# A change to a kernel

A Trainium2 kernel in raw Bass. Each change is traced through the code before it is run; then its result is given, and at the end why.

## The inputs

From the reference program:

~~~python
kernel_name = 'mk_adj_preln_d2_adj_r2_84d26c'
_drawn_inputs = setup_inputs
def setup_inputs(seed: int=0):
    np.random.seed(seed)
    _w = jnp.asarray
    def _rec_inputs():
        import jax
        import jax.numpy as jnp
        _gk = jax.random.key(seed)
        x = -0.0005207 + 1.001 * jax.random.normal(jax.random.fold_in(_gk, 1), (4096, 128), jnp.float32)
        _a = jax.random.bernoulli(jax.random.fold_in(_gk, 2), 0.00195312, (4096, 4096))
        _a = jnp.logical_or(_a, jnp.swapaxes(_a, -1, -2))
        _a = jnp.logical_or(_a, jnp.eye(4096, dtype=bool))
        adj = _a.astype(jnp.int32)
        return (x, adj)
    x, adj = _rec_inputs()
    def _L0_gnn_setup():
        import math
        import jax, jax.numpy as jnp
        import numpy as np
        N = 4096
        F_IN = 128
        F_OUT = 128
        key = jax.random.key(seed)
        ks = jax.random.split(key, 9)
        s = 1.0 / math.sqrt(F_IN)
        return {'x': jax.random.normal(ks[0], (N, F_IN), dtype=jnp.float32), 'adj': jax.random.randint(ks[1], (N, N), 0, 2, dtype=jnp.int32), 'Wq': jax.random.uniform(ks[2], (F_OUT, F_IN), jnp.float32, -s, s), 'bq': jax.random.uniform(ks[3], (F_OUT,), jnp.float32, -s, s), 'Wk': jax.random.uniform(ks[4], (F_OUT, F_IN), jnp.float32, -s, s), 'bk': jax.random.uniform(ks[5], (F_OUT,), jnp.float32, -s, s), 'Wv': jax.random.uniform(ks[6], (F_OUT, F_IN), jnp.float32, -s, s), 'bv': jax.random.uniform(ks[7], (F_OUT,), jnp.float32, -s, s)}
    _L0_gnn_all = _L0_gnn_setup()
    _L0_gnn_in = {k: v for k, v in _L0_gnn_all.items() if k in ('Wq', 'bq', 'Wk', 'bk', 'Wv', 'bv')}
    del _L0_gnn_all
    def _L1_gnn_setup():
        import jax, jax.numpy as jnp
        import numpy as np
        NEG_INF = -9000000000000000.0
        key = jax.random.key(seed)
        k1, k2, k3, k4 = jax.random.split(key, 4)
        N, F = (4096, 128)
        node = jax.random.normal(k1, (N, F), dtype=jnp.float32)
        adj = jax.random.randint(k2, (N, N), 0, 2, dtype=jnp.int32)
        W = jax.random.normal(k3, (F, F), dtype=jnp.float32) * (1.0 / np.sqrt(F))
        a = jax.random.normal(k4, (2 * F, 1), dtype=jnp.float32) * (1.0 / np.sqrt(F))
        return {'node': node, 'adj': adj, 'W': W, 'a': a}
    _L1_gnn_all = _L1_gnn_setup()
    _L1_gnn_in = {k: v for k, v in _L1_gnn_all.items() if k in ('W', 'a')}
    del _L1_gnn_all
    return {'x': x, 'adj': adj, 'L0_gnn_Wq': _L0_gnn_in['Wq'], 'L0_gnn_bq': _L0_gnn_in['bq'], 'L0_gnn_Wk': _L0_gnn_in['Wk'], 'L0_gnn_bk': _L0_gnn_in['bk'], 'L0_gnn_Wv': _L0_gnn_in['Wv'], 'L0_gnn_bv': _L0_gnn_in['bv'], 'L1_gnn_W': _L1_gnn_in['W'], 'L1_gnn_a': _L1_gnn_in['a']}
def setup_inputs(seed=0):
    import zlib
    import numpy as np
    out = dict(_drawn_inputs(seed))
    spreads = {}
    factors = {'L0_gnn_Wq': 5.81, 'L0_gnn_bq': 8.0, 'L0_gnn_Wk': 5.347, 'L0_gnn_bk': 8.0}
    for name, (base, spread) in spreads.items():
        noise = np.random.default_rng([zlib.crc32(name.encode()), seed]).standard_normal(out[name].shape)
        drawn = base * np.exp(spread * noise) if base else spread * noise
        out[name] = jnp.asarray(drawn.astype(out[name].dtype))
    for name, factor in factors.items():
        out[name] = (out[name] * factor).astype(out[name].dtype)
    return out
~~~

## The kernel

This version passes the check below. Parts that the changes do not touch are left out, as marked.

~~~python
from contextlib import ExitStack
import concourse.bass as bass
from concourse import mybir
DT = mybir.dt
F32, F32R, BF16, FP8, I32, U32, U16, U8 = DT.float32, DT.float32r, DT.bfloat16, DT.float8e4, DT.int32, DT.uint32, DT.uint16, DT.uint8
ALU = mybir.AluOpType
ACT = mybir.ActivationFunctionType
AX = mybir.AxisListType
N = 4096
D = 128
T = N // D
NC = T // 4
PART = 1024
NP = N // PART
NEG = -9000000000000000.0
LEAK = 0.01
EPS = 1e-5
LOWEST = -3.4028235e38
# ... lines 19 to 21 left out
class Steps:
    def __init__(self, eng, sem, base=0):
        self.eng, self.sem, self.base, self.n = eng, sem, base, 0
# ... lines 25 to 27 left out
    def wait(self):
        self.eng.wait_ge(self.sem, self.base + self.n)
# ... lines 30 to 32 left out
def wait(eng, sem, value):
    if not isinstance(value, int) or value > 0:
        eng.wait_ge(sem, value)
def low_half(words):
    return words.bitcast(BF16)[:, 0::2]
def high_half(words):
    return words.bitcast(BF16)[:, 1::2]
def norm_and_project(nc, tag, ident, eps, x_sb, stats, xc, hT, hooks, jobs, job_sems, x_in=None):
    def sem(name):
        return ctx.enter_context(nc.semaphore(f"{tag}_{name}"))
# ... lines 43 to 45 left out
    with ExitStack() as ctx:
# ... lines 47 to 56 left out
        bn, moments, root, rstd, shift = (stats[k] for k in ("bn", "moments", "root", "rstd", "shift"))
# ... lines 58 to 64 left out
        def _(act):
# ... lines 66 to 74 left out
            def normalise(c):
                act.wait_ge(inverse_ready, c + 1)
                for t in range(4 * c, 4 * c + 4):
                    last = nc.scalar.activation(xc[:, t, :], x_sb[:, t, :], ACT.Identity, bias=shift[:, t:t + 1],
                                                scale=rstd[:, t:t + 1])
                last.then_inc(h_ready, 1)
# ... lines 81 to 102 left out
        def _(dve):
            steps = Steps(dve, own)
            hook("vector", dve, steps)
            def moments_of(c):
                dve.wait_ge(x_in[c], 16)
                for t in range(4 * c, 4 * c + 4):
                    last = nc.vector.bn_stats(bn[:, t, :], x_sb[:, t, :])
                steps.do(last)
                for t in range(4 * c, 4 * c + 4):
                    last = nc.vector.bn_aggr(moments[:, t, :], bn[:, t, :])
                last.then_inc(var_ready, 1)
            def all_moments():
# ... lines 115 to 121 left out
                nc.vector.scalar_tensor_tensor(out=var, in0=var, scalar=1.0 / D, in1=root[:],
                                               op0=ALU.mult, op1=ALU.add).then_inc(var_ready, 1)
            def inverse(c):
# ... lines 125 to 127 left out
                if x_in:
                    nc.vector.scalar_tensor_tensor(out=shift[:, cs], in0=moments[:, cs, 0], scalar=-1.0, in1=rstd[:, cs],
                                                   op0=ALU.mult, op1=ALU.mult).then_inc(inverse_ready, 1)
            def normalise(c):
                for t in range(4 * c, 4 * c + 4):
                    last = nc.vector.tensor_scalar(xc[:, t, :], x_sb[:, t, :], moments[:, t, 0:1], rstd[:, t:t + 1],
                                                   ALU.subtract, ALU.mult)
                last.then_inc(h_ready, 1)
# ... lines 136 to 184 left out
def build(nc, x, adj, wq, bq, wk, bk, wv, bv, w1, a1, out):
# ... lines 186 to 189 left out
    with ExitStack() as whole:
        def sb(ctx, name, shape, dt):
            return ctx.enter_context(nc.sbuf_tensor(name, shape, dt))
        def pb(ctx, name, shape, dt=F32):
            return ctx.enter_context(nc.psum_tensor(name, shape, dt))
        def sem(name):
            return whole.enter_context(nc.semaphore(name))
        ident = sb(whole, "ident", [D, D], F32)
        ones = sb(whole, "ones", [D, D], F32)
        eps = sb(whole, "eps", [D, 1], F32)
        w_next = sb(whole, "w_next", [D, D], F32)
        wa = sb(whole, "wa", [D, 2], F32)
        wa_rep = sb(whole, "wa_rep", [D, D], F32)
        bv_rep = sb(whole, "bv_rep", [D, D], F32)
        x_sb = sb(whole, "x_sb", [D, T, D], F32)
        stats = dict(bn=sb(whole, "bn", [D, T, 6], F32), moments=sb(whole, "moments", [D, T, 2], F32),
                     root=sb(whole, "root", [D, T], F32), rstd=sb(whole, "rstd", [D, T], F32), shift=sb(whole, "shift", [D, T], F32))
        row_max = sb(whole, "row_max", [D, 4, NP], F32)
        neg_max = sb(whole, "neg_max", [D, 4], F32)
        row_sum = sb(whole, "row_sum", [D, 4, NP], F32)
        pool_gate = sb(whole, "pool_gate", [D, 5], F32)
        table_gate = sb(whole, "table_gate", [D, 3], F32)
        gate = sb(whole, "gate", [D, 4 * NP + 1], F32)
        inv_sum = sb(whole, "inv_sum", [D, 2], F32)
        const_ready, loaded, x_in = sem("const_ready"), sem("weights_loaded"), [sem(f"x_in{c}") for c in range(NC)]
        turn_done, turn_read = sem("weight_turned"), sem("turned_copied")
        extras_done, vectors_in = sem("extras_done"), sem("vectors_loaded")
        adj_in = [sem("adj_in_even"), sem("adj_in_odd")]
        words_in = [sem("words_in_even"), sem("words_in_odd")]
        def use_table(n, function):
            nc.scalar.activation(table_gate[:, n:n + 1], eps[:], function)
# ... lines 221 to 228 stand in the diff
                xc = sb(c1, "xc", [D, T, D], F32)
                hT = sb(c1, "hT", [D, N], F32)
                raw = [sb(c1, f"raw_w{i}", [D, D], F32) for i in range(3)] + [w_next]
                turned = [sb(c1, f"turned_w{i}", [D, D], F32) for i in range(4)]
                a_cols = sb(c1, "a_cols", [D, 2], F32)
                bias = sb(c1, "bias", [D, 3], F32)
                bv_row = sb(c1, "bv_row", [1, D], F32)
                pw = pb(c1, "pw", [D, 512])
                def load_x(sp):
                    for c in range(NC):
                        sp.dma_start(x_sb[:, 4 * c:4 * c + 4, :].rearrange("p (g k) f -> p g k f", k=2), x_tiles[c]).then_inc(x_in[c], 16)
                    sp.wait_ge(loaded, 16 * len(weights))
                    for b in range(2):
                        sp.dma_start(adj_sb[b][:], adj_tiles[0, b // 2, b % 2]).then_inc(adj_in[b], 16)
                def constants(pool):
                    pool.memset(eps[:], EPS).then_inc(const_ready, 1)
                    pool.memset(ident[:], 0.0).then_inc(const_ready, 1)
                    pool.wait_ge(const_ready, 2)
                    pool.affine_select(out=ident[:], in_=ident[:], compare_op=ALU.not_equal, fill=1.0, base=0,
                                       pattern=[[-1, D]], channel_multiplier=1).then_inc(const_ready, 1)
                    pool.memset(ones[:], 1.0).then_inc(const_ready, 1)
                    for dst, src in vectors:
                        pool.dma_start(dst, src).then_inc(vectors_in, 16)
# ... lines 252 to 254 left out
                           (bv_row[:], bv.rearrange("(o f) -> o f", o=1)),
                           (a_cols[:, 0:1], a1[0:D, :]), (a_cols[:, 1:2], a1[D:2 * D, :])]
                def load_weights(act):
                    act.wait_ge(const_ready, 1)
                    use_table(0, ACT.Sqrt)
                    for dst, src in weights:
                        act.dma_start(dst, src).then_inc(loaded, 16)
# ... lines 262 to 267 stand in the diff
                        nc.vector.tensor_copy(turned[i][:], pw[:, D * i:D * i + D]).then_inc(turn_read, 1)
                def constants_in(pe):
                    pe.wait_ge(const_ready, 4)
                def turn_weights(pe):
                    pe.wait_ge(loaded, 16 * len(weights))
                    for i in range(4):
                        last = nc.tensor.transpose(pw[:, D * i:D * i + D], raw[i][:], ident[:])
# ... lines 275 to 280 left out
                def copy_extras(dve, steps):
                    dve.wait_ge(extras_done, 1)
                    steps.do(nc.vector.tensor_copy(wa[:], pw[:, 0:2]))
                    nc.vector.tensor_copy(bv_rep[:], pw[:, D:2 * D])
                    nc.vector.tensor_scalar(wa_rep[:], ident[:], 0.0, wa[:, 0:1], ALU.mult, ALU.add)
                def cols(c):
                    return slice(512 * c, 512 * c + 512)
                def by_tile(ps):
# ... lines 289 to 299 stand in the diff
                    return nc.scalar.activation(k_hi[:, cols(c)], ps[:], ACT.Identity, bias=bias[:, 1:2])
                def k_low(ps, c):
                    return nc.vector.scalar_tensor_tensor(out=k_lo[:, cols(c)], in0=ps[:], scalar=bias[:, 1:2],
                                                          in1=k_hi[:, cols(c)].bitcast(F32), op0=ALU.add, op1=ALU.subtract)
                def v_product(ps, c):
                    for b in range(4):
# ... lines 306 to 308 left out
                def v_high(ps, c):
                    return nc.scalar.activation(v_parts[:, 4 * c:4 * c + 4, 0, :], by_tile(ps), ACT.Copy)
                def v_low(ps, c):
                    return nc.vector.tensor_tensor(v_parts[:, 4 * c:4 * c + 4, 1, :], by_tile(ps),
                                                   v_parts[:, 4 * c:4 * c + 4, 0, :], ALU.subtract)
                norm_and_project(nc, "first", ident, eps, x_sb, stats, xc, hT,
# ... lines 315 to 329 stand in the diff
            STEPS = 3
# ... lines 331 to 357 stand in the diff
                        wait(sp, bytes_ready, 4 * c + b - 1)
                        sp.dma_start(adj_sb[b % 2][:], adj_tiles[c, b // 2, b % 2]).then_inc(adj_in[b % 2], 16)
# ... lines 360 to 399 stand in the diff
                        steps.do(nc.gpsimd.tensor_tensor(att_exp[:], att_exp[:], ones[:], ALU.subtract))
# ... lines 401 to 441 stand in the diff
                        nc.scalar.activation(att_neg[:], att[:], ACT.Relu, scale=-1.0).then_inc(att_cut, 1)
                        nc.scalar.activation(att_pos[:], att[:], ACT.Relu)
                        act.wait_ge(att_cut, s + 1)
                        nc.scalar.activation(att_exp[:], att_neg[:], ACT.Exp, scale=-1.0).then_inc(att_exp_ready, 1)
                    copy_q(0, 0)
# ... lines 447 to 509 stand in the diff
                    def moments_of(s):
                        last = s if isinstance(s, int) else bass.ds(s, 1)
                        xs, bn = x_sb[:, last], stats["bn"][:, last]
# ... lines 513 to 555 stand in the diff
                            col = slice(PART * k + 512 * h, PART * k + 512 * h + 512)
                            o = ps_s[k % 2][:, 512 * h:512 * h + 512]
                            nc.tensor.matmul(o, q[:, 0, :], k_hi[:, col], start=True, stop=False)
# ... lines 559 to 613 stand in the diff
            neg_s2 = sb(second, "neg_s2", [D, T], F32)
            s1_row = sb(second, "s1_row", [D, N], F32)
            v1 = [sb(second, f"v1_{i}", [D, T, D + 1], F32) for i in range(2)]
            h_sum = sb(second, "h_sum", [D, D], F32)
            top = sb(second, "top", [D, 2], F32)
            top_turned = sb(second, "top_turned", [2, 1], F32)
# ... lines 620 to 625 left out
            def sign_bytes(par, src, t):
                return nc.scalar.activation(by_key_tile(lower[par], t), src.rearrange("p (s i) -> p s i", s=4), ACT.Sign,
                                            bias=s_col[:, t, 1:2], saturate=False)
# ... lines 629 to 631 left out
            def load_mask(sp, g, b, par):
                dst = upper[par][:, PART * b:PART * b + PART].bitcast(BF16).rearrange("w (c i) -> w c i", i=D)
                sp.dma_start(dst, mask_dram[g, b], transpose=True).then_inc(words_in[par], 16)
# ... lines 635 to 637 left out
            def cut_lower(par, b):
                up, low = (m[par][:, PART * b:PART * b + PART] for m in (upper, lower))
                return nc.vector.scalar_tensor_tensor(out=low, in0=low, scalar=4, in1=up, op0=ALU.logical_shift_right,
                                                      op1=ALU.bitwise_and)
            def cut_upper(par, b):
                up, low = (m[par][:, PART * b:PART * b + PART] for m in (upper, lower))
                return nc.vector.tensor_tensor(up, up, low, ALU.bitwise_xor)
            signs_ready, scaled_ready, lower_ready, parts_ready = (
                sem("signs_ready"), sem("mask_scaled"), sem("lower_part_ready"), sem("mask_cut"))
            with ExitStack() as c3:
# ... lines 648 to 652 left out
                high_out, product_read = sem("second_high_out"), sem("second_product_read")
                top_ready, top_t, top_d, top_b = sem("top_ready"), sem("top_turned"), sem("top_diag_ready"), sem("top_spread")
                def first_masks(sp):
# ... lines 656 to 658 left out
                    for g in range(2):
                        sp.wait_ge(words_in[g], 64)
# ... lines 661 to 672 left out
                def weigh(ps, c):
                    nc.vector.tensor_scalar(neg_s2[:, 4 * c:4 * c + 4], s_col[:, 4 * c:4 * c + 4, 1], -1.0, None, ALU.mult)
                    for i in range(2):
                        w = v1[i][:, 4 * c:4 * c + 4, D]
                        last = nc.vector.scalar_tensor_tensor(out=v1[i][:, 4 * c:4 * c + 4, 0:D], in0=chunk(h_sb, c), scalar=0.0,
# ... lines 678 to 707 left out
                def find_top(dve, steps):
# ... lines 709 to 715 left out
                    nc.vector.tensor_scalar(hT_diag[:], ident[:], hT_total[:], None, ALU.mult).then_inc(top_ready, 1)
# ... lines 717 to 724 left out
                    nc.vector.tensor_scalar(top_diag[:], ident[0:2, 0:2], top_turned[:], None, ALU.mult).then_inc(top_d, 1)
# ... lines 726 to 741 left out
            prep_exp, ac_ready = sem("prep_exponents"), sem("ac_ready")
            row_copied, strip_done = sem("row_copied"), sem("strip_summed")
# ... lines 744 to 750 left out
            with ExitStack() as c4:
# ... lines 752 to 764 left out
                ps_t = [pb(c4, f"g_ps_t{i}", [D, 512]) for i in range(2)]
                ps_a = pb(c4, "g_ps_acc", [D, 2, D])
                s2_row = s1_row
                acc_g = sums[0][:, 0].rearrange("p f k -> p (f k)")[:, 0:2 * D].rearrange("p (k f) -> p k f", k=2)
                scores = big[0][:].bitcast(F32)
# ... lines 770 to 791 left out
                def _(sp):
                    def fast(sp):
                        def store(g, b):
                            sp.wait_ge(epi2, 4 * g + b + 1)
                            sp.dma_start(out_tiles[g, b // 2, b % 2], res[b % 2][:]).then_inc(stored[b % 2], 16)
# ... lines 797 to 825 left out
                def _(dve):
# ... lines 827 to 886 left out
                    def general(dve):
# ... lines 888 to 902 left out
                        def strip(s):
                            steps = Steps(dve, g_own, G_STEPS * s)
                            dve.wait_ge(g_adj, 16 * s + 16)
                            src = adj_g.rearrange("p (g w k) -> p g k w", w=D, k=2)
# ... lines 907 to 915 left out
                            for k in range(NP):
                                part = slice(PART * k, PART * k + PART)
# ... lines 918 to 937 left out
                def _(act):
                    def fast(act):
# ... lines 940 to 950 left out
                        def body(g, par, more=True):
                            if more:
                                act.wait_ge(signs_ready, g + 1)
                                src = (slice(512 * (g + 1), 512 * (g + 2)) if isinstance(g, int) else bass.ds(g * 512 + 512, 512))
# ... lines 955 to 972 left out
                    def general(act):
                        nc.scalar.activation(h_parts[:, :, 0, :], h_sb[:], ACT.Relu).then_inc(g_high, 1)
                        def strip(s):
                            act.wait_ge(g_max, s + 1)
                            nc.scalar.activation(scores, scores, ACT.Exp, bias=neg_max[:, 0:1],
                                                 accum_out=row_sum[:, 0, 0:1]).then_inc(g_exp, 1)
# ... lines 979 to 990 left out
                def _(pe):
# ... lines 992 to 1006 left out
                    def general(pe):
# ... lines 1008 to 1011 left out
                        def strip(s):
                            pe.wait_ge(g_split, s + 1)
                            wait(pe, g_acc, s)
                            for j in range(NC + 1):
                                if j < NC:
                                    wait(pe, g_pT, 8 * s + j - 1)
                                    for i in range(4):
                                        col = 512 * j + D * i
# ... lines 1020 to 1048 left out
~~~

## The check

Each version is built for the chip and then run in the instruction-level simulator with its race detector on. The run must end, and the outputs must be finite and agree with the reference within bounds. A version can fail by a data race, a semaphore race, a deadlock, NaN or inf, wrong values, a read of memory that it has not written, or a refusal by the build. The simulator fills memory that was never written with NaN and refuses most reads of bytes that still belong to an earlier tile.

## Change 1, to the kernel above

~~~diff
--- before.py
+++ after.py
@@ -221,8 +221,8 @@
         with ExitStack() as first:
             k_hi = sb(first, "k_hi", [D, N], F32R)
             k_lo = sb(first, "k_lo", [D, N], F32R)
-            q_hi = sb(first, "q_hi", [D, N], F32)
-            q_lo = sb(first, "q_lo", [D, N], F32)
+            q_sb = sb(first, "q_sb", [D, N], F32)
+            ident_half = sb(first, "ident_half", [D, D], BF16)
             v_parts = sb(first, "v_parts", [D, T, 2, D], BF16)
             adj_sb = [sb(first, f"adj_sb{i}", [D, N], I32) for i in range(2)]
             with ExitStack() as c1:
@@ -262,6 +262,7 @@
                 def copy_turned(dve, steps):
                     dve.wait_ge(vectors_in, 16 * len(vectors))
                     nc.vector.tensor_scalar(bias[:, 2:3], bias[:, 0:1], float(D) ** -0.5, None, ALU.mult)
+                    nc.vector.tensor_copy(ident_half[:], ident[:])
                     dve.wait_ge(turn_done, 1)
                     nc.vector.tensor_scalar(turned[0][:], pw[:, 0:D], float(D) ** -0.5, None, ALU.mult).then_inc(turn_read, 1)
                     for i in range(1, 4):
@@ -289,11 +290,8 @@
                     return ps[:].rearrange("p (t f) -> p t f", f=D)
                 def q_product(ps, c):
                     return nc.tensor.matmul(ps[:], turned[0][:], hT[:, cols(c)], start=True, stop=True)
-                def q_high(ps, c):
-                    return nc.scalar.activation(q_hi[:, cols(c)].bitcast(F32R), ps[:], ACT.Identity, bias=bias[:, 2:3])
-                def q_low(ps, c):
-                    return nc.vector.scalar_tensor_tensor(out=q_lo[:, cols(c)], in0=ps[:], scalar=bias[:, 2:3],
-                                                          in1=q_hi[:, cols(c)], op0=ALU.add, op1=ALU.subtract)
+                def q_copy(ps, c):
+                    return nc.vector.tensor_scalar(q_sb[:, cols(c)], ps[:], bias[:, 2:3], None, ALU.add)
                 def k_product(ps, c):
                     return nc.tensor.matmul(ps[:], turned[1][:], hT[:, cols(c)], start=True, stop=True)
                 def k_high(ps, c):
@@ -315,15 +313,17 @@
                                  dict(sync=load_x, gpsimd=constants, scalar=load_weights, vector_early=copy_turned,
                                       tensor=constants_in, tensor_early=turn_weights, tensor_end=extras,
                                       vector_end=copy_extras),
-                                 [(q_product, q_high, q_low), (k_product, k_high, k_low), (v_product, v_high, v_low)],
+                                 [(k_product, k_high, k_low), (v_product, v_high, v_low), (q_product, None, q_copy)],
                                  (sem("first_high_out"), sem("first_product_read")), x_in)
             mask_ready = sem("mask_ready")
-            q_ready, s_ready, masked = sem("q_strip_ready"), sem("scores_ready"), sem("scores_masked")
-            max_ready, exp_done, low_ready = sem("max_ready"), sem("exp_done"), sem("pT_low_ready")
-            t_done, pT_ready, pv_done = sem("p_transposed"), sem("pT_ready"), sem("pv_done")
+            q_ready, q_low_ready = sem("q_strip_ready"), sem("q_low_ready")
+            s_ready, masked = sem("scores_ready"), sem("scores_masked")
+            max_ready, exp_done, low_done = sem("max_ready"), sem("exp_done"), sem("low_parts_made")
+            t_done, hiT_ready, pv_done = sem("high_parts_turned"), sem("hiT_ready"), sem("pv_done")
+            lowT_in = [sem(f"low_parts_turned{k}") for k in range(NP)]
             acc_out, att_ready, att_exp_ready, epi_done = (
                 sem("acc_out"), sem("att_ready"), sem("att_exp_ready"), sem("epilogue_done"))
-            att_cut = sem("att_cut")
+            att_cut, turn_gate = sem("att_cut"), sem("low_turn_gate")
             own, pool_own = sem("vector_steps"), sem("pool_steps")
             gate_ready = sem("pool_gate_ready")
             bytes_ready, m_stored = sem("mask_bytes_ready"), [sem("even_masks_stored"), sem("odd_masks_stored")]
@@ -331,27 +331,36 @@
             with ExitStack() as c2:
                 mask = [sb(c2, f"mask_neg{i}", [D, N], BF16) for i in range(2)]
                 scores = [sb(c2, f"scores{i}", [D, N], F32) for i in range(2)]
-                pT_high = [sb(c2, f"pT_high{i}", [D, 512], BF16) for i in range(4)]
-                pT_low = [sb(c2, f"pT_low{i}", [D, 512], BF16) for i in range(4)]
+                hiT = [sb(c2, f"hiT{i}", [D, PART], BF16) for i in range(NP)]
+                low = sb(c2, "low", [D, N], BF16)
+                lowT = sb(c2, "lowT", [D, T, D], BF16)
                 q_strip = [sb(c2, f"q_strip{i}", [D, 2, D], F32R) for i in range(2)]
                 acc_sb = sb(c2, "acc_sb", [D, 2, D], F32)
                 att = sb(c2, "att", [D, D], F32)
                 att_pos = sb(c2, "att_pos", [D, D], F32)
                 att_neg = sb(c2, "att_neg", [D, D], F32)
                 att_exp = sb(c2, "att_exp", [D, D], F32)
+                mask_bytes = [sb(c2, f"mask_bytes{i}", [D, N], U8) for i in range(2)]
                 ps_s = [pb(c2, f"ps_s{i}", [D, PART]) for i in range(2)]
-                ps_t = [pb(c2, f"ps_t{i}", [D, 512]) for i in range(3)]
-                ps_a = pb(c2, "ps_acc", [D, 2, D])
-                mask_bytes = [sb(c2, f"mask_bytes{i}", [D, N], U8) for i in range(2)]
+                ps_t = [pb(c2, f"ps_t{i}", [D, PART], BF16) for i in range(2)]
+                ps_a = [pb(c2, f"ps_acc{i}", [D, 512]) for i in range(2)]
                 block = c2.enter_context(nc.Block())
+                def part(k):
+                    return slice(PART * k, PART * k + PART)
+                def has(c, b, off):
+                    return not isinstance(c, int) or 0 <= 4 * c + b + off < T
+                def at(c, b, off):
+                    return (c + (b + off) // 4, (b + off) % 4)
+                def strip_cols(n):
+                    return bass.ds(n * D, D) if not isinstance(n, int) else slice(n * D, n * D + D)
                 def all_periods(eng, period):
                     for b in range(4):
-                        period(0, b, 2)
+                        period(0, b)
                     with eng.Fori(1, NC - 1) as c:
                         for b in range(4):
-                            period(c, b, 2)
+                            period(c, b)
                     for b in range(4):
-                        period(NC - 1, b, min(3 - b, 2))
+                        period(NC - 1, b)
                 @block.sync
                 def _(sp):
                     def load(c, b):
@@ -360,40 +369,67 @@
                     def store(c, b):
                         sp.wait_ge(bytes_ready, 4 * c + b + 1)
                         sp.dma_start(mask_dram[c, b], mask_bytes[b % 2][:].bitcast(BF16)).then_inc(m_stored[b % 2], 16)
+                    def turn_low(c, b, k):
+                        s = 4 * c + b
+                        sp.wait_ge(low_done, 4 * s + k + 1)
+                        if not (isinstance(s, int) and s == 0):
+                            sp.wait_ge(pv_done, 8 * s + 2 * k - 6)
+                        sp.sem_inc(turn_gate, 1)
+                        sp.dma_start(lowT[:, 8 * k:8 * k + 8, :], low[:, part(k)], transpose=True).then_inc(lowT_in[k], 16)
                     load(0, 2)
                     store(0, 0)
                     load(0, 3)
                     store(0, 1)
-                    with sp.Fori(1, NC) as c:
-                        for b in range(4):
-                            load(c, b)
-                            store(c - 1 if b < 2 else c, (b + 2) % 4)
-                    store(NC - 1, 2)
-                    store(NC - 1, 3)
+                    turn_low(0, 0, 0)
+                    turn_low(0, 0, 1)
+                    def period(c, b):
+                        turn_low(c, b, 2)
+                        turn_low(c, b, 3)
+                        if has(c, b, 4):
+                            load(*at(c, b, 4))
+                        if has(c, b, 2):
+                            store(*at(c, b, 2))
+                        if has(c, b, 1):
+                            turn_low(*at(c, b, 1), 0)
+                            turn_low(*at(c, b, 1), 1)
+                    all_periods(sp, period)
                     for b in range(2):
                         sp.wait_ge(m_stored[b], 16 * T // 2)
                 @block.gpsimd
                 def _(pool):
                     nc.gpsimd.memset(pool_gate[:, 0:1], 0.0).then_inc(gate_ready, 1)
                     pool.wait_ge(gate_ready, 1)
+                    def pass_gate(b):
+                        nc.gpsimd.tensor_tensor(pool_gate[:, 1 + b:2 + b], pool_gate[:, 0:1], pool_gate[:, 0:1], ALU.add)
                     def make_bytes(c, b):
                         s = 4 * c + b
                         pool.wait_ge(adj_in[b % 2], 32 * c + 16 * (b // 2 + 1))
-                        if not (isinstance(c, int) and s < 2):
+                        if not (isinstance(s, int) and s < 2):
                             pool.wait_ge(m_stored[b % 2], 16 * (s // 2) if isinstance(s, int) else 32 * c + 16 * (b // 2))
                         if not isinstance(s, int):
-                            nc.gpsimd.tensor_tensor(pool_gate[:, 1 + b:2 + b], pool_gate[:, 0:1], pool_gate[:, 0:1], ALU.add)
-                        nc.gpsimd.tensor_scalar(mask_bytes[b % 2][:], adj_sb[b % 2][:], 1.0, 0.0, ALU.min, ALU.max).then_inc(bytes_ready, 1)
+                            pass_gate(b)
+                        for k in range(NP):
+                            last = nc.gpsimd.tensor_scalar(mask_bytes[b % 2][:, part(k)], adj_sb[b % 2][:, part(k)], 1.0, 0.0,
+                                                           ALU.min, ALU.max)
+                        last.then_inc(bytes_ready, 1)
                     def make_mask(c, b):
                         s = 4 * c + b
                         pool.wait_ge(bytes_ready, s + 1)
-                        if not (isinstance(c, int) and s < 2):
+                        if not (isinstance(s, int) and s < 2):
                             pool.wait_ge(masked, 4 * (s - 2) + 4)
                         if not isinstance(s, int):
-                            nc.gpsimd.tensor_tensor(pool_gate[:, 1 + b:2 + b], pool_gate[:, 0:1], pool_gate[:, 0:1], ALU.add)
-                        out = mask[b % 2][:].rearrange("p (g k w) -> p g k w", w=D, k=2)
-                        src = mask_bytes[b % 2][:].rearrange("p (g w k) -> p g k w", w=D, k=2)
-                        nc.gpsimd.tensor_scalar(out, src, -NEG, NEG, ALU.mult, ALU.add).then_inc(mask_ready, 1)
+                            pass_gate(b)
+                        for k in range(NP):
+                            out = mask[b % 2][:, part(k)].rearrange("p (g k w) -> p g k w", w=D, k=2)
+                            src = mask_bytes[b % 2][:, part(k)].rearrange("p (g w k) -> p g k w", w=D, k=2)
+                            nc.gpsimd.tensor_scalar(out, src, -NEG, NEG, ALU.mult, ALU.add).then_inc(mask_ready, 1)
+                    def q_low(c, b):
+                        s = 4 * c + b
+                        pool.wait_ge(q_ready, s + 1)
+                        if not isinstance(s, int):
+                            pass_gate(b)
+                        nc.gpsimd.tensor_tensor(q_strip[b % 2][:, 1, :], q_sb[:, strip_cols(s)],
+                                                q_strip[b % 2][:, 0, :].bitcast(F32), ALU.subtract).then_inc(q_low_ready, 1)
                     def add_elu(s):
                         steps = Steps(pool, pool_own, 2 * s)
                         pool.wait_ge(att_exp_ready, s + 1)
@@ -401,41 +437,44 @@
                         steps.do(nc.gpsimd.tensor_tensor(att_exp[:], att_exp[:], att_pos[:], ALU.add))
                         xs = x_sb[:, s, :] if isinstance(s, int) else x_sb[:, bass.ds(s, 1), :].rearrange("p o f -> p (o f)")
                         nc.gpsimd.tensor_tensor(xs, xs, att_exp[:], ALU.add).then_inc(epi_done, 1)
+                    q_low(0, 0)
+                    q_low(0, 1)
                     for b in range(3):
                         make_bytes(0, b)
                         if b < 2:
                             make_mask(0, b)
-                    def period(c, b, ahead):
-                        last = isinstance(c, int) and c == NC - 1
-                        if not (isinstance(c, int) and 4 * c + b < 2):
-                            add_elu(4 * c + b - 2)
-                        if not (last and b > 1):
-                            make_mask(c + (b + 2) // 4, (b + 2) % 4)
-                        if not (last and b > 0):
-                            make_bytes(c + (b + 3) // 4, (b + 3) % 4)
+                    def period(c, b):
+                        if has(c, b, 2):
+                            make_mask(*at(c, b, 2))
+                            q_low(*at(c, b, 2))
+                        if has(c, b, -3):
+                            add_elu(4 * c + b - 3)
+                        if has(c, b, 3):
+                            make_bytes(*at(c, b, 3))
                     all_periods(pool, period)
-                    add_elu(T - 2)
-                    add_elu(T - 1)
+                    for s in range(T - 3, T):
+                        add_elu(s)
                 @block.scalar
                 def _(act):
-                    def copy_q(t, par):
-                        src = bass.ds(t * D, D) if not isinstance(t, int) else slice(t * D, t * D + D)
-                        nc.scalar.activation(q_strip[par][:, 0, :], q_hi[:, src], ACT.Copy).then_inc(q_ready, 1)
-                        nc.scalar.activation(q_strip[par][:, 1, :], q_lo[:, src], ACT.Copy).then_inc(q_ready, 1)
+                    def copy_q(n, par):
+                        if not (isinstance(n, int) and n < 2):
+                            act.wait_ge(s_ready, 4 * (n - 2) + 4)
+                        nc.scalar.activation(q_strip[par][:, 0, :], q_sb[:, strip_cols(n)], ACT.Copy).then_inc(q_ready, 1)
                     def exps(n, bn, k):
                         if k == 0:
                             act.wait_ge(max_ready, n + 1)
-                        sc = scores[bn % 2][:, PART * k:PART * k + PART]
+                        sc = scores[bn % 2][:, part(k)]
                         nc.scalar.activation(sc, sc, ACT.Exp, bias=neg_max[:, bn:bn + 1],
                                              accum_out=row_sum[:, bn, k:k + 1]).then_inc(exp_done, 1)
-                    def copy_pT(s, j):
-                        act.wait_ge(t_done, 8 * s + j + 1)
-                        wait(act, pv_done, 8 * s + j - 3)
-                        nc.scalar.activation(pT_high[j % 4][:], ps_t[j % 3][:], ACT.Copy).then_inc(pT_ready, 1)
-                    def acc_copy(s):
+                    def copy_hiT(s, k):
+                        act.wait_ge(t_done, 4 * s + k + 1)
+                        wait(act, pv_done, 8 * s + 2 * k - 6)
+                        nc.scalar.activation(hiT[k][:], ps_t[k % 2][:], ACT.Copy).then_inc(hiT_ready, 1)
+                    def acc_copy(s, b):
                         act.wait_ge(pv_done, 8 * s + 8)
                         wait(act, att_ready, s)
-                        nc.scalar.activation(acc_sb[:], ps_a[:], ACT.Copy).then_inc(acc_out, 1)
+                        nc.scalar.activation(acc_sb[:].rearrange("p k f -> p (k f)"), ps_a[b % 2][:, 0:2 * D],
+                                             ACT.Copy).then_inc(acc_out, 1)
                     def elu_exp(s):
                         act.wait_ge(att_ready, s + 1)
                         wait(act, epi_done, s)
@@ -447,63 +486,56 @@
                     copy_q(1, 1)
                     for k in range(NP):
                         exps(0, 0, k)
-                    def period(c, b, ahead):
+                    def period(c, b):
                         s, bn = 4 * c + b, (b + 1) % 4
-                        first = isinstance(c, int) and c == 0 and b == 0
-                        copy_pT(s, 0)
-                        if not first:
-                            acc_copy(s - 1)
-                        if ahead == 2:
-                            act.wait_ge(s_ready, 4 * s + 4)
+                        ahead = has(c, b, 1)
+                        copy_hiT(s, 0)
+                        if has(c, b, 2):
                             copy_q(s + 2, b % 2)
-                        copy_pT(s, 1)
-                        copy_pT(s, 2)
-                        copy_pT(s, 3)
+                        copy_hiT(s, 1)
+                        copy_hiT(s, 2)
                         if ahead:
                             exps(s + 1, bn, 0)
                             exps(s + 1, bn, 1)
-                        copy_pT(s, 4)
-                        copy_pT(s, 5)
+                        if has(c, b, -1):
+                            acc_copy(s - 1, b + 1)
+                        copy_hiT(s, 3)
                         if ahead:
                             exps(s + 1, bn, 2)
-                        copy_pT(s, 6)
-                        if ahead:
                             exps(s + 1, bn, 3)
-                        copy_pT(s, 7)
-                        if not first:
-                            elu_exp(s - 1)
+                        if has(c, b, -2):
+                            elu_exp(s - 2)
                     all_periods(act, period)
-                    acc_copy(T - 1)
+                    elu_exp(T - 2)
+                    acc_copy(T - 1, 3)
                     elu_exp(T - 1)
                     use_table(1, ACT.Sqrt)
                 @block.vector
                 def _(dve):
-                    def add_mask(n, bn, ks):
-                        if ks[0] == 0:
-                            dve.wait_ge(mask_ready, n + 1)
-                        for k in ks:
-                            wait(dve, t_done, 8 * (n - 2) + 2 * k + 2)
-                            dve.wait_ge(s_ready, 4 * n + k + 1)
-                            nc.vector.memset(gate[:, NP * bn + k:NP * bn + k + 1], 0.0)
-                            part = slice(PART * k, PART * k + PART)
-                            nc.vector.tensor_tensor_reduce(
-                                out=scores[bn % 2][:, part], in0=ps_s[k % 2][:], in1=mask[bn % 2][:, part], scale=1.0,
-                                scalar=LOWEST, op0=ALU.add, op1=ALU.max, accum_out=row_max[:, bn, k:k + 1]).then_inc(masked, 1)
+                    def add_mask(n, bn, k):
+                        dve.wait_ge(mask_ready, 4 * n + k + 1)
+                        wait(dve, t_done, 4 * (n - 2) + k + 1)
+                        dve.wait_ge(s_ready, 4 * n + k + 1)
+                        nc.vector.memset(gate[:, NP * bn + k:NP * bn + k + 1], 0.0)
+                        nc.vector.tensor_tensor_reduce(
+                            out=scores[bn % 2][:, part(k)], in0=ps_s[k % 2][:], in1=mask[bn % 2][:, part(k)], scale=1.0,
+                            scalar=LOWEST, op0=ALU.add, op1=ALU.max, accum_out=row_max[:, bn, k:k + 1]).then_inc(masked, 1)
                     def find_max(n, bn):
                         dve.wait_ge(masked, 4 * n + 4)
                         nc.vector.tensor_reduce(out=neg_max[:, bn:bn + 1], in_=row_max[:, bn, :], axis=AX.X,
                                                 op=ALU.max, negate=True).then_inc(max_ready, 1)
-                    def low_part(s, j):
-                        dve.wait_ge(pT_ready, 8 * s + j + 1)
-                        nc.vector.tensor_tensor(pT_low[j % 4][:], ps_t[j % 3][:], pT_high[j % 4][:],
-                                                ALU.subtract).then_inc(low_ready, 1)
+                    def low_part(s, b, k):
+                        dve.wait_ge(exp_done, 4 * s + k + 1)
+                        wait(dve, lowT_in[k], 16 * s)
+                        p = scores[b % 2][:, part(k)]
+                        nc.vector.tensor_tensor(low[:, part(k)], p, high_half(p), ALU.subtract).then_inc(low_done, 1)
                     def normalise(s, b):
                         steps = Steps(dve, own, STEPS * s)
                         steps.do(nc.vector.tensor_reduce(out=inv_sum[:, 0:1], in_=row_sum[:, b, :], axis=AX.X, op=ALU.add))
                         steps.do(nc.vector.reciprocal(inv_sum[:, 1:2], inv_sum[:, 0:1]))
                         dve.wait_ge(acc_out, s + 1)
                         wait(dve, att_exp_ready, s)
-                        wait(dve, epi_done, s)
+                        wait(dve, epi_done, s - 1)
                         steps.do(nc.vector.tensor_tensor(acc_sb[:, 0, :], acc_sb[:, 0, :], acc_sb[:, 1, :], ALU.add))
                         nc.vector.scalar_tensor_tensor(out=att[:], in0=acc_sb[:, 0, :], scalar=inv_sum[:, 1:2], in1=bv_rep[:],
                                                        op0=ALU.mult, op1=ALU.add).then_inc(att_ready, 1)
@@ -513,43 +545,46 @@
                         if not isinstance(s, int):
                             xs, bn = (m.rearrange("p o f -> p (o f)") for m in (xs, bn))
                         nc.vector.bn_stats(bn, xs)
-                    add_mask(0, 0, (0, 1, 2, 3))
+                    for k in range(NP):
+                        add_mask(0, 0, k)
                     find_max(0, 0)
-                    add_mask(1, 1, (0, 1))
-                    def period(c, b, ahead):
+                    add_mask(1, 1, 0)
+                    low_part(0, 0, 0)
+                    low_part(0, 0, 1)
+                    add_mask(1, 1, 1)
+                    def period(c, b):
                         s, bn = 4 * c + b, (b + 1) % 4
-                        first = isinstance(c, int) and c == 0 and b == 0
-                        low_part(s, 0)
+                        ahead = has(c, b, 1)
+                        low_part(s, b, 2)
                         if ahead:
-                            add_mask(s + 1, bn, (2,))
-                        low_part(s, 1)
+                            add_mask(s + 1, bn, 2)
+                        low_part(s, b, 3)
                         if ahead:
-                            add_mask(s + 1, bn, (3,))
+                            add_mask(s + 1, bn, 3)
                             find_max(s + 1, bn)
-                        low_part(s, 2)
-                        low_part(s, 3)
-                        if not first:
-                            normalise(s - 1, (b + 3) % 4)
-                        if ahead == 2:
-                            add_mask(s + 2, (b + 2) % 4, (0,))
-                        low_part(s, 4)
-                        low_part(s, 5)
-                        low_part(s, 6)
-                        if ahead == 2:
-                            add_mask(s + 2, (b + 2) % 4, (1,))
-                        low_part(s, 7)
-                        if not first and not (isinstance(c, int) and s < 2):
-                            moments_of(s - 2)
+                        if has(c, b, -2):
+                            normalise(s - 2, (b + 2) % 4)
+                        if has(c, b, 2):
+                            add_mask(s + 2, (b + 2) % 4, 0)
+                        if ahead:
+                            low_part(s + 1, bn, 0)
+                            low_part(s + 1, bn, 1)
+                        if has(c, b, 2):
+                            add_mask(s + 2, (b + 2) % 4, 1)
+                        if has(c, b, -4):
+                            moments_of(s - 4)
                     all_periods(dve, period)
+                    normalise(T - 2, 2)
+                    moments_of(T - 4)
                     normalise(T - 1, 3)
-                    moments_of(T - 2)
-                    dve.wait_ge(epi_done, T)
-                    moments_of(T - 1)
+                    for s in range(T - 3, T):
+                        dve.wait_ge(epi_done, s + 1)
+                        moments_of(s)
                 @block.tensor
                 def _(pe):
                     def make_scores(n, bn, k):
                         if k == 0:
-                            pe.wait_ge(q_ready, 2 * n + 2)
+                            pe.wait_ge(q_low_ready, n + 1)
                         wait(pe, masked, 4 * n + k - 1)
                         q = q_strip[bn % 2]
                         for h in range(2):
@@ -559,55 +594,62 @@
                             nc.tensor.matmul(o, q[:, 0, :], k_lo[:, col], start=False, stop=False)
                             last = nc.tensor.matmul(o, q[:, 1, :], k_hi[:, col], start=False, stop=True)
                         last.then_inc(s_ready, 1)
-                    def transpose(s, b, j):
+                    def turn_high(s, b, k):
+                        pe.wait_ge(exp_done, 4 * s + k + 1)
+                        wait(pe, hiT_ready, 4 * s + k - 1)
+                        high = high_half(scores[b % 2][:, part(k)])
+                        for i in range(8):
+                            block_of = slice(D * i, D * i + D)
+                            last = nc.tensor.transpose(ps_t[k % 2][:, block_of], high[:, block_of], ident_half[:])
+                        last.then_inc(t_done, 1)
+                    def times_v(s, b, j):
                         if j % 2 == 0:
-                            pe.wait_ge(exp_done, 4 * s + j // 2 + 1)
-                        wait(pe, low_ready, 8 * s + (j - 2 if j >= 3 else (-1, 0, -2)[j]))
+                            pe.wait_ge(hiT_ready, 4 * s + j // 2 + 1)
+                            pe.wait_ge(lowT_in[j // 2], 16 * s + 16)
+                        if j == 0:
+                            wait(pe, acc_out, s - 1)
+                        acc = ps_a[b % 2]
                         for i in range(4):
-                            col = 512 * j + D * i
-                            last = nc.tensor.transpose(ps_t[j % 3][:, D * i:D * i + D], scores[b % 2][:, col:col + D], ident[:])
-                        last.then_inc(t_done, 1)
-                    def times_v(s, j):
-                        pe.wait_ge(low_ready, 8 * s + j + 1)
-                        if j == 0:
-                            wait(pe, acc_out, s)
-                        for i in range(4):
-                            part = slice(D * i, D * i + D)
                             t = 4 * j + i
-                            nc.tensor.matmul(ps_a[:], pT_high[j % 4][:, part], v_parts[:, t, :, :], start=(t == 0), stop=False)
-                            last = nc.tensor.matmul(ps_a[:, 0, :], pT_low[j % 4][:, part], v_parts[:, t, 0, :], start=False,
+                            high = hiT[j // 2][:, D * (t % 8):D * (t % 8) + D]
+                            nc.tensor.matmul(acc[:, 0:2 * D], high, v_parts[:, t, :, :], start=(t == 0), stop=False)
+                            last = nc.tensor.matmul(acc[:, 0:D], lowT[:, t, :], v_parts[:, t, 0, :], start=False,
                                                     stop=(t == T - 1))
                         last.then_inc(pv_done, 1)
                     for k in range(NP):
                         make_scores(0, 0, k)
                     make_scores(1, 1, 0)
                     make_scores(1, 1, 1)
-                    def period(c, b, ahead):
+                    def period(c, b):
                         s, bn = 4 * c + b, (b + 1) % 4
-                        transpose(s, b, 0)
+                        before, ahead, ahead2 = has(c, b, -1), has(c, b, 1), has(c, b, 2)
+                        turn_high(s, b, 0)
+                        if before:
+                            times_v(s - 1, b + 1, 4)
                         if ahead:
                             make_scores(s + 1, bn, 2)
-                        transpose(s, b, 1)
+                        turn_high(s, b, 1)
+                        if before:
+                            times_v(s - 1, b + 1, 5)
                         if ahead:
                             make_scores(s + 1, bn, 3)
-                        transpose(s, b, 2)
-                        times_v(s, 0)
-                        transpose(s, b, 3)
-                        times_v(s, 1)
-                        if ahead == 2:
+                        if before:
+                            times_v(s - 1, b + 1, 6)
+                        turn_high(s, b, 2)
+                        if before:
+                            times_v(s - 1, b + 1, 7)
+                        if ahead2:
                             make_scores(s + 2, (b + 2) % 4, 0)
-                        transpose(s, b, 4)
-                        times_v(s, 2)
-                        transpose(s, b, 5)
-                        times_v(s, 3)
-                        transpose(s, b, 6)
-                        times_v(s, 4)
-                        if ahead == 2:
+                        times_v(s, b, 0)
+                        turn_high(s, b, 3)
+                        times_v(s, b, 1)
+                        if ahead2:
                             make_scores(s + 2, (b + 2) % 4, 1)
-                        transpose(s, b, 7)
-                        for j in range(5, NC):
-                            times_v(s, j)
+                        times_v(s, b, 2)
+                        times_v(s, b, 3)
                     all_periods(pe, period)
+                    for j in range(4, NC):
+                        times_v(T - 1, 3, j)
         with ExitStack() as second:
             h_sb = sb(second, "h_sb", [D, T, D], F32)
             s_col = sb(second, "s_col", [D, T, 2], F32)
~~~

### Trace

1. Hunks in order.
   - SBUF in `first`: `q_hi` and `q_lo` become `q_sb` and `ident_half`.
   - `copy_turned`: DVE copies `ident` to `ident_half`.
   - Jobs: `q_copy` replaces `q_high`/`q_low`. The order is now k, v, q, with `None` as q's high part.
   - Semaphores: `q_low_ready`, `low_done`, `hiT_ready`, `lowT_in[0..3]` and `turn_gate` are added.
   - `c2` buffers: `hiT`, `low` and `lowT`; `ps_t` is two bf16 tiles and `ps_a` two tiles.
   - SP gains `turn_low` (DMA transposes). Pool splits its work in four and gains `q_low`.
   - ACT, DVE and PE periods are rescheduled. PE turns bf16 high halves, and the P·V product lags by half a strip.

2. SBUF bytes per partition. The printed outer tensors come to about 20616. `first` holds 6·16384 + 256 = 98560. `c2` holds 16384 + 32768 + 8192 + 8192 + 8192 + 2048 + 1024 + 2048 + 8192 = 87040. The sum is about 206216 of about 212,800, and growth over the old version is only 256. It fits.

3. PSUM. `ps_s` takes 2·2 banks, `ps_t` 2·1 (1024 bf16 = 2 KiB) and `ps_a` 2·1, so exactly 8. Each 256-column group in `ps_a` stays in one bank. `start=(t == 0)` clears that bank's bits, and the low product at columns 0:D follows with the bits set. The other strip's group sits in the other bank.

4. Operands. `high_half` gives bf16 at step 2, `ident_half` is bf16 and the output is bf16 in even unit-step runs of 128. The Trainium skill's PSUM page has such transposes land each element at its own address. `low[:, part(k)]` is [128, 1024], and `lowT[:, 8k:8k+8, :]` takes element (w, c, i) from (i, 128c+w), the same form as `load_mask`. dtype is 2 bytes, the queue is SP and the destination is SBUF. All transposes in this block come from one queue, so no second transposing stream exists.

5. Values. p = truncated high + bf16 low. Both are contracted against v, high with both parts and low with the high part, as before. `q_low` subtracts the rounded `q_strip[:, 0]` from `q_sb`, so the two terms sum to q as before. The mask parts of 1024 hold whole 256-column groups, so the permutation is unchanged.

6. Does one semaphore count two `turn_low` DMAs at once? `turn_low(s+1,k)` needs `low_done` 4s+5+k, and that `low_part` waited `lowT_in[k]` at 16(s+1). So at most one is in flight per semaphore. This also protects `low` from early overwrite. `lowT` part k is overwritten after `pv_done` 8s+2k-6 = 8(s-1)+2k+2, the last reader. `hiT[k]` uses the same count.

7. `ps_t[k % 2]`: `turn_high(s,k)` waits `hiT_ready` 4s+k-1, the copy two back. `scores`: `add_mask(n,k)` waits `t_done` 4(n-2)+k+1, which covers PE. DVE's own `low_part` read of the same slot is older than a `find_max` whose `masked` wait lies between. `ps_a[b % 2]`: j=0 waits `acc_out` s-1, so strip s-2 has been copied.

8. `q_strip`: `copy_q(n)` waits `s_ready` 4(n-2)+4. `q_low(n)` waits `q_ready` n+1, and PE waits `q_low_ready` n+1. `mask_ready` is now four per strip, and DVE waits 4n+k+1. `make_mask(s+2)` waits `masked` 4s+4.

9. First trips for deadlock. PE makes scores 0 in full and parts 0 and 1 of strip 1, needing `masked` up to 4. DVE supplies those, then `add_mask(1,1,0)`, then `low_part(0,0)` after `exp_done` 1. SP loads 2, stores 0, loads 3, stores 1, then turns parts 0 and 1. Pool's `make_bytes(0,2)` needs `m_stored[0]` 16, which `store(0,0)` gives.

10. Middle trip s.
    - PE: `times_v(s-1,4..7)` need `lowT_in[2]` and `[3]` at 16s, from SP's period s-1. `turn_high(s,2)` needs `copy_hiT(s,0)`, which needs `pv_done` 8s-6, already met.
    - ACT: `exps(s+1,0)` need `find_max(s+1)`, whose scores PE makes before `times_v(s-1,6)`.
    - DVE: `normalise(s-2)` needs `acc_out` s-1 and `epi_done` s-3, both from period s-1. `low_part(s+1,0)` follows `add_mask(s+2,0)`, which needs PE past `times_v(s-1,7)`, and that needs nothing later.
    - `acc_copy(s-1)` needs `att_ready` s-1, from this `normalise`. `copy_hiT(s,3)` needs `turn_high(s,3)` after `times_v(s,0)`, whose `lowT_in[0]` 16s+16 was issued at the end of SP's period s-1.
    No cycle closes.

11. Does `load(s+4)` starve? It needs `bytes_ready` s+3, and Pool made strip s+2 in period s-1. Pool's `q_low(s+2)` needs `copy_q(s+2)`, which stands behind only `copy_hiT(s,0)`. `elu_exp(s-2)` needs `epi_done` s-2 from `add_elu(s-3)`, whose input came from ACT period s-1.

12. Last trips. Period 31 runs `normalise(29)` and `moments_of(27)`. Then `normalise(30)` waits `epi_done` 29, which makes `moments_of(28)` safe. `elu_exp(30)` waits `att_ready` 31, `acc_copy(31)` waits `pv_done` 256, and `normalise(31)` waits `acc_out` 32. Strips 29 to 31 get explicit waits. In the loop, `moments_of(s-4)` rests on `normalise(s-2)` waiting `epi_done` s-3, exactly strip s-4. The dropped wait of one is covered.

13. Who orders `nc.vector.tensor_copy(ident_half[:], ident[:])` after Pool's `affine_select`? The printed wait before it is `vectors_in`. Those DMAs are issued by Pool after `affine_select`, but Pool waits only `const_ready` 2, the memsets. `const_ready` 4 is waited by PE, and DVE learns of it through `turn_done`, one line later. The Trainium skill's GPSIMD page says consecutive Pool instructions are not a barrier between Q7 cores, so DMA completion alone is weak proof. An earlier DVE wait on PE could close this; the place where `vector_early` is called is left out. This stays open.

14. `(q_product, None, q_copy)`: the code that treats a `None` high part is left out, and so is the handling of job order. The printed lines do not decide either. `q_sb` is written in the first block and read in the next.

15. Weighing. The strip pipeline closes at every count. The riskiest new loop access is `lowT` overwritten by DMA, closed by `sp.wait_ge(pv_done, 8 * s + 2 * k - 6)`. The remaining doubt is the `ident` read of step 13, a possible race that rests on whether Pool's DMA issue counts as following its earlier write. A pass is the more likely forecast, with a data race as the main alternative.

Verdict before the run: it passes the check (chance of passing: 66 in 100).

### Result

The version failed with a data race.

~~~text
RaceCondition: Single-core race (core 0)
READ(ident) without proper synchronization with prior op WRITE(ident) which is Pool instruction #8, but this READ is only synchronized with Pool instructions through #6.
Prior Instruction I-68 :  PL TensorScalarAffineSelect out=[dt.float32@ident_set:[[128, 128], [1, 128]]] in=[R[Pool_val_1065353216_69], dt.float32@ident_set:[[128, 128], [1, 128]]] base=0 pattern=[[-1, 128]] channel_multiplier=1 compare_op=AluOpType.not_equal fill_value=nan  update:S[const_ready]++1
Current Instruction I-231 : DVE TensorCopy out=[dt.bfloat16@ident_half_set:[[128, 128], [1, 128]]] in=[dt.float32@ident_set:[[128, 128], [1, 128]]] 
~~~

## Trying a fix

Step 13 found this fault. Pool #8, the prior instruction, is its `affine_select`; #6, where the DVE copy's knowledge of Pool ends, is likely the `ident` memset. Reading after `turn_done` uses PE's `const_ready` 4 wait, as `copy_extras` does through `extras_done`.

~~~diff
--- before.py
+++ after.py
@@ -263,6 +263,6 @@
                     dve.wait_ge(vectors_in, 16 * len(vectors))
                     nc.vector.tensor_scalar(bias[:, 2:3], bias[:, 0:1], float(D) ** -0.5, None, ALU.mult)
+                    dve.wait_ge(turn_done, 1)
                     nc.vector.tensor_copy(ident_half[:], ident[:])
-                    dve.wait_ge(turn_done, 1)
                     nc.vector.tensor_scalar(turned[0][:], pw[:, 0:D], float(D) ** -0.5, None, ALU.mult).then_inc(turn_read, 1)
                     for i in range(1, 4):
~~~

PE transposes only after `const_ready` 4, so `turn_done` puts the `ident` read after Pool #8. The swap adds no wait, increment or byte; `ident_half` is still written long before the attention block. The remaining risk is a second fault behind the first one, in the rescheduled strip pipeline, the repeated `pass_gate` writes or the left-out handling of `None`. That keeps the chance short of certain. Chance of passing: 77 in 100.

The patched version failed with a data race.

~~~text
RaceCondition: Single-core race (core 0)
WRITE(pool_gate) without proper synchronization with prior op WRITE(pool_gate) which is Pool instruction #78, but this WRITE is only synchronized with Pool instructions through #77.
Prior Instruction I-999 :  PL TensorTensor wait:S[scores_masked]>=R[Pool_tmp_996] out=[dt.float32@pool_gate_set+3:[[5, 128], [1, 1]]] in=[dt.float32@pool_gate_set:[[5, 128], [1, 1]], dt.float32@pool_gate_set:[[5, 128], [1, 1]]] op=AluOpType.add 
Current Instruction I-1005 :  PL TensorTensor wait:S[q_strip_ready]>=R[Pool_tmp_991] out=[dt.float32@pool_gate_set+3:[[5, 128], [1, 1]]] in=[dt.float32@pool_gate_set:[[5, 128], [1, 1]], dt.float32@pool_gate_set:[[5, 128], [1, 1]]] op=AluOpType.add 
~~~

### A second try, on top of the first

The first fault is gone; a fault it hid now shows. Both instructions are Pool gate writes to column 3 of `pool_gate`, so b is 2. The prior one waits `scores_masked`, hence `make_mask`; the current one waits `q_strip_ready`, hence the added `q_low`. It is ordered only through Pool #77, one short of #78. `period` calls them for the same strip, and `q_ready` does not cover the mask's gate. The older pair is ordered: `make_mask` waits `bytes_ready` s+1, counted after the gate of `make_bytes`. The added `pass_gate(b)` is the slip. A repair needs a separate column for `q_low`: 5 to 8, in a `pool_gate` of nine. Each is rewritten four strips later, after `bytes_ready` waits that count later Pool work. All four b values share the slip and the cure.

~~~diff
--- before.py
+++ after.py
@@ -208,5 +208,5 @@
         neg_max = sb(whole, "neg_max", [D, 4], F32)
         row_sum = sb(whole, "row_sum", [D, 4, NP], F32)
-        pool_gate = sb(whole, "pool_gate", [D, 5], F32)
+        pool_gate = sb(whole, "pool_gate", [D, 9], F32)
         table_gate = sb(whole, "table_gate", [D, 3], F32)
         gate = sb(whole, "gate", [D, 4 * NP + 1], F32)
@@ -428,5 +428,5 @@
                         pool.wait_ge(q_ready, s + 1)
                         if not isinstance(s, int):
-                            pass_gate(b)
+                            pass_gate(4 + b)
                         nc.gpsimd.tensor_tensor(q_strip[b % 2][:, 1, :], q_sb[:, strip_cols(s)],
                                                 q_strip[b % 2][:, 0, :].bitcast(F32), ALU.subtract).then_inc(q_low_ready, 1)
~~~

Columns 5 to 8 belong to `q_low` alone, and columns 1 to 4 return to the old order of `make_bytes` before `make_mask`. Four more floats add 16 bytes per partition before any padding, well inside the space left. No count or wait moves. A further race in the strip pipeline could still show, since this run stopped in its early strips, but a recount of the Pool and DVE waits found none. Chance of passing: 79 in 100.

The patched version passed the check.

The pass confirms the set of patches. The swap was run alone and got past the first fault; the second patch was run only on top of it. The patched version was not run on a chip. The swap cures the `ident` read. It holds the copy until PE's transposes are done, though the select alone would do. That PE waits `const_ready` 4 before these transposes, and that `turn_done` counts them, rests on lines left out; the second message, which no longer names `ident`, agrees with it. The second patch separates the gates of `q_low` from the mask gates; both had written the same zeros, to columns that no printed line reads, so no value changes. The second try's "A repair needs a separate column" is too strict: a wait in `q_low` on `mask_ready` for the same strip would also put its gate after the mask's gate, though that was not run. Both edits keep what the change set out to do.

## Why change 1 failed

The rule that decides the first fault comes from its message: a DMA that Pool issues after the select shows, on completion, of Pool's earlier compute only what Pool had itself waited for or drained, here `const_ready` 2. Before the change, no line of `copy_turned` read `ident`, and `copy_extras` reads it after `extras_done`.

The second message gives the rule for the gates: queue order alone does not order two Pool writes to the same bytes. Between them Pool needs a wait that counts the first, or work ordered after it, or an explicit drain. Before the change the two gate users of a column had `bytes_ready` between them.

On a chip, the GPSIMD page says a later Pool instruction is not held back by an earlier one's completion. Whether the vector DMAs, at about 2 µs fixed cost each, could land before the select is not run. A loss would put wrong diagonal entries in `ident_half`.

The trace in hindsight. Step 13 found the exact pair and left it open on "An earlier DVE wait on PE could close this", an ordering that no printed line supplies. Step 15 ranked the race below a pass.

The printed lines leaned the other way. `moments_of` waits only on `x_in`, filled by SP's loads, and on DVE's own steps, and the first printed DVE wait that carries Pool's select is `turn_done`, below the copy. Step 15 also left open that the DMA issue counts as following the earlier write, although step 13 had just cited the GPSIMD page against that.

The second fault was missed altogether. Steps 8 and 11 follow `make_mask` and `q_low` through their counts, but no step follows the scratch column that `pass_gate(b)` now writes three times for one strip, the last two with no wait between them that counts the earlier one. Step 15's "The remaining doubt is the `ident` read" is therefore false.

To carry over. When a change adds an early read of a constant on another engine, find the wait that covers its last writer, here the `affine_select` and not the memset. Of Pool's earlier compute, the completion of a DMA that Pool issued later covers only what Pool had waited for or drained before issuing it. When it adds a call of a helper, check the scratch bytes that the helper writes as well.
